# A change to a kernel

A Trainium2 kernel in raw Bass. Each change is traced through the code before it is run; then its result is given, and at the end why.

## The inputs

From the reference program:

~~~python
kernel_name = 'mk_gnn_preln_d4_gnn_r8_7b6047'
~~~

The reference program's inputs, by name, type and shape:

~~~text
x: float32 [6250, 128]
src: int32 [200000]
dst: int32 [200000]
edge_attr_20: float32 [200000, 20]
edge_type_64: int32 [200000]
edge_weight1: float32 [200000, 1]
L0_gnn_W1: float32 [128, 128]
L0_gnn_b1: float32 [128]
L0_gnn_W2: float32 [128, 128]
L0_gnn_b2: float32 [128]
L1_gnn_W_in: float32 [128, 128]
L1_gnn_W_f1: float32 [20, 128]
L1_gnn_b_f1: float32 [128]
L1_gnn_W_f2: float32 [128, 128]
L1_gnn_b_f2: float32 [128]
L1_gnn_W_o1: float32 [128, 128]
L1_gnn_b_o1: float32 [128]
L1_gnn_W_o2: float32 [128, 128]
L1_gnn_b_o2: float32 [128]
L2_gnn_Wl: float32 [128, 128]
L2_gnn_bl: float32 [128]
L2_gnn_Wr: float32 [128, 128]
L2_gnn_br: float32 [128]
L2_gnn_We: float32 [1, 128]
L2_gnn_att: float32 [128]
L2_gnn_bias_out: float32 [128]
L2_gnn_bn_gamma: float32 [128]
L2_gnn_bn_beta: float32 [128]
L3_gnn_rel_embed_weight: float32 [64, 128]
L3_gnn_W: float32 [128, 128]
~~~

## The kernel

This version passes the check below. Parts that the changes do not touch are left out, as marked.

~~~python
from contextlib import ExitStack
import concourse.bass as bass
from concourse import mybir
F32 = mybir.dt.float32
BF16 = mybir.dt.bfloat16
I32 = mybir.dt.int32
ALU = mybir.AluOpType
ACT = mybir.ActivationFunctionType
AX = mybir.AxisListType.X
P = 128
NODES = 6250
D = 128
# ... lines 13 to 16 left out
WIN = (NODES + P - 1) // P
WP = WIN + 1
LAST = NODES - (WIN - 1) * P
KG = 4
GE = KG * P
U = 4
NG = (EDGES // GE + 1 + WIN + U - 1) // U * U
T = 10
NCH = (EDGES + GE + P * T - 1) // (P * T)
J = NCH * T
# ... lines 27 to 29 left out
RW = 4
C_WT, C_SRC, C_DST, C_TYPE = 0, 1, 2, 3
TURNS = NG // (2 * U)
MW = 132
PACK = 9
M_SRC, M_DST, M_TYPE, M_BASE = 128, 129, 130, 131
# ... lines 36 to 49 left out
class Since:
    def __init__(self):
        self.counts = {}
# ... lines 53 to 57 left out
    def passed(self, n, *sems):
        for sem in sems:
            self.counts[sem.name] = self(sem) + n
def program(nc, x, src, dst, attr, etype, weight, W1, b1, W2, b2, W_in, W_f1, b_f1, W_f2, b_f2,
            W_o1, b_o1, W_o2, b_o2, Wl, bl, Wr, br, We, att, bias_out, bn_g, bn_b, rel, WT3, out):
    since = Since()
    top = ExitStack()
    def sb(stack, name, shape, dt=F32):
        return stack.enter_context(nc.sbuf_tensor(name, shape, dt))
    def pb(stack, name, shape, dt=F32):
        return stack.enter_context(nc.psum_tensor(name, shape, dt))
    def sem(name, stack=top):
# ... lines 70 to 72 left out
    with top:
# ... lines 74 to 88 left out
        iota_b = sb(top, "iota_b", [P, P], BF16)
        iota_f, half_less = sb(top, "iota_f", [P, P]), sb(top, "half_less", [P, WP + 1])
        ident = sb(top, "ident", [P, P])
        ident_b = sb(top, "ident_b", [P, P], BF16)
        own_b, far_b = sb(top, "own_b", [P, P], BF16), sb(top, "far_b", [P, P], BF16)
        before = sb(top, "before", [P, P])
        ones = sb(top, "ones", [P, P])
        ones_b = sb(top, "ones_b", [P, P], BF16)
# ... lines 97 to 102 left out
        weights = {}
        for name, w in dict(W1=W1, W2=W2, W_in=W_in, W_f2=W_f2, W_o1=W_o1, W_o2=W_o2, Wl=Wl, Wr=Wr,
                            WT3=WT3).items():
            weights[name] = sb(top, "w_" + name, [P, D]), w
        w_f1 = sb(top, "w_f1", [RBF, D])
        rows = {}
# ... lines 109 to 117 stand in the diff
        chain = sem("chain")
        linked = [0]
        def link(eng, ins):
            linked[0] += 1
            ins.then_inc(chain, 1)
            eng.wait_ge(chain, linked[0])
        k = Kit()
        k.nc, k.since, k.link, k.chain, k.linked, k.sem, k.sb, k.pb = nc, since, link, chain, linked, sem, sb, pb
# ... lines 126 to 128 left out
        k.iota_b, k.iota_f, k.half_less, k.ident, k.ident_b, k.own_b, k.far_b = iota_b, iota_f, half_less, ident, ident_b, own_b, far_b
        k.pair_lists, k.pair_bases, k.softs, k.wrows, k.gtable = pair_lists, pair_bases, softs, wrows, gtable
        k.before, k.ones, k.ones_b, k.glist, k.gbase = before, ones, ones_b, glist, gbase
        k.gsame = gsame
        k.plan, k.pbase, k.pfresh, k.store = plan, pbase, pfresh, store
        k.count, k.first = ([sb(top, f"{n}{o}", [P, WP]) for o in range(2)] for n in ("count", "first"))
        k.scans = [sb(top, f"scan{i}", [P, WP]) for i in range(2)]
# ... lines 136 to 142 stand in the diff
        k.staging, k.staging_t = staging, staging_t
        k.src_win = k.staging[:, :].bitcast(BF16)[:, 0:J]
        k.src_id, k.src_base = k.staging_t[:, 0:NG], k.staging_t[:, NG:2 * NG]
        k.attr_copied = sem("attr_copied")
        k.xs = sb(top, "xs", [P, WIN, D])
        k.hs = sb(top, "hs", [P, WIN, D])
        k.acc = sb(top, "acc", [P, WP, MW])
        k.near = sb(top, "near", [P, WP, 3 * D], BF16)
        k.stat = [sb(top, f"stat{i}", [P, WIN]) for i in range(2)]
        k.top, k.begun, k.loading = top, sem("begun"), sem("loading")
        k.stage = {n: sem(n) for n in (
            "rel_ready", "onehot_ready", "onehot_turned", "onehotT_ready", "summed", "added",
            "attr_turned", "attrT_ready", "hidden_ready", "size_ready", "exps_ready", "logs_ready", "positive_ready",
            "soft_ready",
            "filter_ready", "far_ready", "message_ready",
# ... lines 158 to 164 stand in the diff
            "normed", "shifted", "high", "freed", "row_made", "row_out")}
        k.moments = staging[:, 0:6 * WIN].rearrange("p (w m) -> p w m", m=6)
        k.loads_in, k.gathered = ([sem(f"{n}{u}") for u in range(2 * U)] for n in ("loads_in", "gathered"))
        k.valid, k.part_row = sb(top, "valid", [P, 1]), sb(top, "valid_i", [P, 1], I32)
        k.group_lists = GroupLists(k, top)
# ... lines 170 to 192 left out
def split3(nc, link, hi, mid, lo, source, rest):
    link(nc.vector.tensor_copy(hi, source))
    link(nc.vector.tensor_tensor(rest, source, hi, ALU.subtract))
    link(nc.vector.tensor_copy(mid, rest))
    link(nc.vector.tensor_tensor(rest, rest, mid, ALU.subtract))
    link(nc.vector.tensor_copy(lo, rest))
def pack_edges(k, kept):
    nc, link, sb = k.nc, k.link, k.sb
# ... lines 201 to 204 left out
    xs, hs, acc, near = k.xs, k.hs, k.acc, k.near
# ... lines 206 to 212 left out
    with ExitStack() as own:
# ... lines 214 to 229 left out
        rest = sb(own, "x_rest", [P, 2, 4 * D])
# ... lines 231 to 233 left out
        made, cast, loaded, rel_in, cleared, packed, rec_out, windowed, signed = (
            sem(n) for n in ("made", "cast", "loaded", "rel_in", "cleared", "packed", "rec_out", "windowed", "signed"))
# ... lines 236 to 238 left out
        def split_weights(eng, done):
# ... lines 240 to 242 left out
            nc_eng.tensor_tensor(wt_rest[:, :], e_wt[:, :], wt_parts[0][:, :], ALU.subtract).then_inc(wt_split, 1)
# ... lines 244 to 246 left out
            nc_eng.tensor_tensor(wt_parts[2][:, :], wt_rest[:, :], wt_parts[1][:, :], ALU.subtract).then_inc(wt_split, 1)
# ... lines 248 to 254 left out
        parts = [(0, 16), (16, 32), (32, WIN - 1)]
        tally_ps, tallies_ps = k.psum[2][0:64, :], k.psum[3][:, 0:64]
        chunks = [slice(0, 393), slice(393, 786), slice(786, 1178), slice(1178, J)]
        assert J == 1570
        def split_pad(t, view):
            pairs = [(t[lo:hi, :], view[lo * J:hi * J].rearrange("(p j) -> p j", p=hi - lo)) for lo, hi in ((0, 112), (112, FULL))]
# ... lines 261 to 267 stand in the diff
                def load_end(i):
                    for to, of in split_pad((ends + [e_wt])[i], flats[i]):
# ... lines 270 to 286 left out
                for i in range(NB):
                    w, n = BLOCKS[i]
                    sp.wait_ge(row_made, i + 1)
                    sp.dma_start(k.table3[w * P:(w + n) * P, :].rearrange("(w p) c -> p w c", p=P), near[:, w:w + n, :]).then_inc(row_out, 16)
                sp.wait_ge(zeroed, 2)
                sp.dma_start(k.table3[WIN * P:WP * P, :], near[:, WIN, :]).then_inc(row_out, 16)
# ... lines 293 to 298 left out
            def _(pool):
# ... lines 300 to 302 left out
                pool.memset(k.ident[:, :], 0.0).then_inc(made, 1)
# ... lines 304 to 314 left out
                for i, col in ((1, C_DST), (0, C_SRC), (2, C_TYPE)):
                    pool.wait_ge(end_in[i], 48)
                    nc.gpsimd.tensor_copy(ri[:, :, col], ends[i][:, :]).then_inc(packed, 1)
                pool.wait_ge(end_in[3], 48)
                nc.gpsimd.tensor_copy(rec[:, :, C_WT], e_wt[:, :]).then_inc(packed, 1)
                for i in range(NB):
                    w, n = BLOCKS[i]
                    pool.wait_ge(normed, i + 1)
                    nc.gpsimd.tensor_copy(near[:, w:w + n, 0:D], hs[:, w:w + n, :]).then_inc(high, 1)
                split_weights(pool, 0)
            @block.scalar
            def _(act):
                for half in range(2):
                    act.dma_start(rel_f[half * NTYPE:(half + 1) * NTYPE, :], k.rel).then_inc(rel_in, 16)
                for t, w in k.weights.values():
                    act.dma_start(t[:, :], w).then_inc(loaded, 16)
                for t, b in k.rows.values():
                    act.dma_start(t[:, :], b.rearrange("(a n) -> a n", a=1)).then_inc(loaded, 16)
                for t, b in k.wide.values():
                    b = b if len(b.shape) == 2 else b.rearrange("(a n) -> a n", a=1)
# ... lines 335 to 340 stand in the diff
                act.wait_ge(rooted, 3)
                for i in range(NB):
                    w, n = BLOCKS[i]
                    for v in range(w, w + n):
                        last = nc.scalar.activation(hs[:, v, :], xs[:, v, :], ACT.Relu, bias=shift[:, v:v + 1], scale=root[:, v:v + 1])
                    last.then_inc(normed, 1)
                for part in ATTR_PARTS:
                    act.dma_start(k.eattr[part, :], k.attr[part, :]).then_inc(k.attr_copied, 16)
# ... lines 349 to 353 left out
                act.wait_ge(loaded, 16 * n_loads)
            @block.tensor
            def _(pe):
# ... lines 357 to 361 left out
                nc.tensor.matmul(k.psum[1][:, 0:2], k.ones[:, :], dropped[:, :], start=True, stop=True).then_inc(turned_up, 1)
# ... lines 363 to 373 left out
            def _(dve):
                dve.wait_ge(spaced, 1)
                nc.vector.tensor_scalar(ends[1][tail], ends[1][tail], P - 1, WIN * P, ALU.bitwise_and, ALU.bitwise_or).then_inc(cleared, 1)
                nc.vector.memset(xs[:, WIN - 1, :], 0.0).then_inc(zeroed, 1)
                dve.wait_ge(spaced, 2)
                nc.vector.tensor_scalar(ends[0][tail], ends[0][tail], P - 1, WIN * P, ALU.bitwise_and, ALU.bitwise_or).then_inc(cleared, 1)
# ... lines 380 to 382 left out
                nc.vector.memset(near[:, WIN, :], 0.0).then_inc(zeroed, 1)
# ... lines 384 to 389 left out
                nc.vector.tensor_copy(k.ident_b[:, :], k.ident[:, :]).then_inc(cast, 1)
# ... lines 391 to 436 left out
                for i in range(NB):
# ... lines 438 to 441 left out
                    hi, mid, lo = (near[:, w:w + n, p * D:(p + 1) * D] for p in range(3))
# ... lines 443 to 468 left out
        part, part_to = sb(own, "part", [P, T, RW]), sb(own, "part_to", [P, T], I32)
# ... lines 470 to 579 left out
        sb = lambda name, shape, dt=F32: k.sb(own, "lists_" + name, shape, dt)
# ... lines 581 to 600 left out
        k, nc, link = self.k, self.k.nc, self.k.link
# ... lines 602 to 639 left out
        k, nc, link = self.k, self.k.nc, self.k.link
# ... lines 641 to 661 left out
    nc, xs, hs, acc = k.nc, k.xs, k.hs, k.acc
# ... lines 663 to 670 left out
        sb = lambda name, shape: k.sb(own, "sum_" + name, shape)
        total, total_t, hidden_t = (sb(n, [P, 2, 4 * D]) for n in ("total", "total_t", "hidden_t"))
        col, wide = sb("b1", [P, 1]), sb("b2", [P, D])
        W1, W2 = k.weights["W1"][0], k.weights["W2"][0]
        turn_ps, lift_ps, out_ps = k.psum[0:2], k.psum[2:4], k.psum[4:6]
# ... lines 676 to 759 left out
        total_t, col = k.sb(own, "lift_t", [P, 2, 4 * D]), k.sb(own, "lift_b", [P, 1])
# ... lines 761 to 817 left out
        wide = k.sb(own, "add_b", [P, D])
        out_ps = k.psum[4:6]
# ... lines 820 to 856 left out
    nc, xs, hs, st = k.nc, k.xs, k.hs, k.moments
# ... lines 858 to 862 left out
        sb = lambda name, shape, dt=F32: k.sb(own, f"{near_W}_{name}", shape, dt)
        mean2, gap, var, root, shift = (sb(n, [P, WIN]) for n in ("mean2", "gap", "var", "root", "shift"))
        fresh_t, rest, dots = (k.acc[:, :, :].rearrange("p w c -> p (w c)")[:, i * 8 * D:(i + 1) * 8 * D].rearrange("p (b c) -> p b c", b=b)
                               for i, b in enumerate((2, 2, 8)))
        wide = {b: sb("wide_" + b, [P, D]) for b in biases}
# ... lines 868 to 987 left out
    sems = [*k.stage.values(), *k.rows_in]
# ... lines 989 to 998 left out
    def turn(self):
        self.kept = {}
# ... lines 1001 to 1006 left out
class Stages:
    def __init__(self, k, leads):
        self.sems = [k.stage[name] for name in leads]
        self.lead = dict(zip([sem.name for sem in self.sems], leads.values()))
        assert not any(k.since(sem) for sem in self.sems)
        k.since.passed(1, *self.sems)
    def start(self, eng, *sems):
        for sem in sems:
            eng.sem_inc(sem, CREDIT - self.lead[sem.name])
    def wait(self, eng, now, sem, g, a, behind=0):
        eng.wait_ge(sem, now(g, a - behind + 1 + CREDIT - self.lead[sem.name]))
# ... lines 1018 to 1042 left out
def skewed(eng, *stages, counts=None, turn=U, total=NG, exact=False, first=None):
    most = max(lead for lead, _ in stages)
    for n in range(-most, 0):
        for lead, stage in stages:
            if n + lead >= 0:
                stage(0, n + lead)
    if first:
        first()
    whole = (total - 2 * turn) // turn * turn if exact else total
    with eng.Fori(0, whole, turn) as g:
        if counts:
            counts.turn()
        for u in range(turn):
            for lead, stage in stages:
                stage(g, u + lead)
    for n in range(whole, total):
        for lead, stage in stages:
            if n + lead < total:
                stage(0, n + lead)
# ... lines 1062 to 1068 left out
        place, engines=[eng.engine], min_val=least, max_val=most,
# ... lines 1070 to 1082 left out
def pair_group(eng, k, o, n):
    return numbers(k, eng, k.plan[o][0:1, 1, bass.ds(n, 1)], NGA, 1)[0]
# ... lines 1085 to 1088 left out
def slot_of(group, slots=2 * U):
    return (group + (slots - 1)) & (slots - 1)
def sum_targets(k):
    nc = k.nc
    LOAD, SENT, FREE = 10, 3, 0
    FETCH, HOT, SUM, ADD = 6, 2, 1, 0
    TAKE, ATTR, HIDDEN, POSITIVE, SOFT, STORE = 10, 7, 6, 5, 1, 0
    S, H = 2 * U, U
    stages = Stages(k, dict(rel_ready=HOT, onehot_ready=HOT, summed=SUM, added=ADD, kept=ADD, attr_turned=ATTR, attrT_ready=ATTR,
                            hidden_ready=HIDDEN, size_ready=HIDDEN, exps_ready=HIDDEN, logs_ready=HIDDEN, positive_ready=POSITIVE,
                            soft_ready=SOFT))
# ... lines 1100 to 1102 left out
    wait, start = stages.wait, stages.start
    loads_in, gathered = k.loads_in, k.gathered
    s_load, s_gather = [k.since(x) for x in loads_in], [k.since(x) for x in gathered]
    with ExitStack() as own:
        sb = lambda name, shape, dt=F32: k.sb(own, "t_" + name, shape, dt)
        plan, base, same = k.plan[0], k.pbase[0], k.pfresh[0]
# ... lines 1109 to 1114 left out
        rows, ends, rel = sb("rows", [P, S, KG, RW]), sb("ends", [P, S, KG, RW]), sb("rel", [P, H, KG])
        hot, cur = sb("hot", [P, H, KG, P], BF16), sb("cur", [P, U, D])
        mine, pos = sb("mine", [P, J], BF16), sb("pos", [P, J])
        pos_i = pos[:, :].bitcast(I32)
        far = k.near[:, 0:S * KG, :]
# ... lines 1120 to 1125 left out
        rest = k.near[:, S * KG:WIN, :].rearrange("p w c -> p (w c)").bitcast(F32)
        soft = rest[:, 0:U * GE].rearrange("p (u c) -> p u c", u=U)
# ... lines 1128 to 1133 left out
        def slot_count(now, g, a, each, base=0):
# ... lines 1135 to 1138 left out
        with nc.Block() as block:
# ... lines 1140 to 1186 left out
            def _(dve):
# ... lines 1188 to 1210 left out
                def one_hot(g, a):
                    u, h = a % S, a % H
                    dve.wait_ge(ends_in[u], slot_count(now, g, a, 16))
                    wait(dve, now, summed, g, a, H)
                    nc.vector.tensor_scalar(rel[:, h, :], ends[:, u, :, C_DST].bitcast(I32), base[:, bass.ds(g + a, 1)],
                                            None, ALU.subtract).then_inc(rel_ready, 1)
                    wait(dve, now, rel_ready, g, a)
                    for q in range(KG):
                        last = nc.vector.tensor_scalar(hot[:, h, q, :], k.iota_b[:, :], rel[:, h, q:q + 1], None, ALU.is_equal)
                    last.then_inc(onehot_ready, 1)
# ... lines 1221 to 1227 left out
                def rank(g, a):
                    w, phase = bass.ds(g + a // S * S, 1), a % S
                    part = slice(0, half) if phase < 5 else slice(half, J)
# ... lines 1231 to 1265 left out
            def _(act):
# ... lines 1267 to 1274 left out
                def load(g, a):
# ... lines 1276 to 1327 left out
            def _(pe):
# ... lines 1329 to 1334 left out
                def total(g, a):
                    group = pair_group(pe, k, 0, g + a)
                    slot = slot_of(group) * KG
# ... lines 1338 to 1366 left out
def sum_messages(k):
    nc, o = k.nc, 1
    LOAD, HOT, SUM, ADD = 6, 2, 1, 0
    S, H = 2 * U, U
    stages = Stages(k, dict(onehot_ready=HOT, summed=SUM, added=ADD, kept=ADD))
    onehot_ready, summed, added, kept = stages.sems
    wait, start = stages.wait, stages.start
    loads_in, by_pool = k.loads_in, k.gathered
    s_load, s_pool = [k.since(x) for x in loads_in], [k.since(x) for x in by_pool]
    with ExitStack() as own:
        rows, hot = k.sb(own, "m_rows", [P, S, KG, MW]), k.sb(own, "m_hot", [P, H, KG, P])
        cur = k.sb(own, "m_cur", [P, U, D])
        spread = [P, KG, P]
        with nc.Block() as block:
            @block.sync
            def _(sp):
                now = Counts(sp)
                def load(g, a):
# ... lines 1385 to 1393 left out
            def _(pool):
                now = Counts(pool)
                def load(g, a):
# ... lines 1397 to 1403 left out
                for u in range(1, S, 2):
                    pool.wait_ge(by_pool[u], s_pool[u] + len(range(u, NG + LOAD, S)) * 16)
            @block.vector
            def _(dve):
# ... lines 1408 to 1411 left out
                def one_hot(g, a):
                    u = a % S
                    in_sem, since = (by_pool[u], s_pool[u]) if u % 2 else (loads_in[u], s_load[u])
                    dve.wait_ge(in_sem, now(g, since + 16 * (a // S + 1), 16 // S))
                    wait(dve, now, summed, g, a, H)
                    nc.vector.scalar_tensor_tensor(
                        hot[:, a % H, :, :], k.iota_b[:, :].unsqueeze(1).to_broadcast(spread), k.gbase[:, bass.ds(g + a, 1)],
                        rows[:, u, :, M_SRC].bitcast(I32).unsqueeze(2).to_broadcast(spread), ALU.add, ALU.is_equal)\
                        .then_inc(onehot_ready, 1)
                def add(g, a):
# ... lines 1422 to 1425 left out
                    nc.vector.scalar_tensor_tensor(cur[:, u, :], cur[:, (u - 1) % U, :], k.gsame[:, bass.ds(g + a, 1)],
                                                   k.psum[a % 2][:, 0:D], ALU.mult, ALU.add).then_inc(added, 1)
                skewed(dve, (HOT, one_hot), (ADD, add), counts=now, turn=S)
            @block.scalar
            def _(act):
                now = Counts(act)
                start(act, kept)
                def keep(g, a):
# ... lines 1434 to 1438 left out
                    nc.scalar.activation(k.acc[:, w, 0:D], cur[:, a % U, :].unsqueeze(1), ACT.Copy).then_inc(kept, 1)
                skewed(act, (ADD, keep), counts=now, turn=S)
            @block.tensor
            def _(pe):
                now = Counts(pe)
                start(pe, summed)
                def total(g, a):
                    u = a % S
                    wait(pe, now, onehot_ready, g, a)
                    wait(pe, now, added, g, a, 2)
                    for q in range(KG):
                        last = nc.tensor.matmul(k.psum[a % 2][:, 0:D], hot[:, a % H, q, :], rows[:, u, q, 0:D],
                                                start=q == 0, stop=q == KG - 1)
                    last.then_inc(summed, 1)
                skewed(pe, (SUM, total), counts=now, turn=S)
    for u in range(S):
# ... lines 1455 to 1481 stand in the diff
        lists = k.group_lists
        over = lambda g, a: isinstance(g, int) and a > LASTG
        def slot_count(now, g, a, each, base=0):
            return now(g, base + each * (a // S + 1), each // S)
        with nc.Block() as block:
            @block.sync
            def _(sp):
# ... lines 1489 to 1501 left out
                def done(g, a):
                    if over(g, a):
                        return
                    sp.wait_ge(message_ready, pairs_until(sp, k, 0, g + a))
# ... lines 1506 to 1514 left out
            def _(pool):
# ... lines 1516 to 1527 left out
                skewed(pool, (0, scatter), counts=now, turn=S, total=NGA, exact=True)
            @block.vector
            def _(dve):
                now = Counts(dve)
                nc.vector.memset(pad[:, :, :], 0.0).then_inc(padded, 1)
                dve.wait_ge(padded, 1)
# ... lines 1534 to 1581 stand in the diff
                nc.vector.memset(k.gsame[:, 0:1], 0.0)
                nc.vector.memset(k.pfresh[1][:, 0:1], 0.0)
                k.link(dve, nc.vector.tensor_tensor(k.gsame[:, 1:], k.gbase[:, 1:], k.gbase[:, 0:NL - 1], ALU.is_equal))
                k.link(dve, nc.vector.tensor_tensor(k.pfresh[1][:, 1:], k.pbase[1][:, 1:], k.pbase[1][:, 0:NL - 1], ALU.is_equal))
                k.link(dve, nc.vector.tensor_scalar(k.pfresh[1][:, :], k.pfresh[1][:, :], -BIG, BIG, ALU.mult, ALU.add))
# ... lines 1587 to 1593 stand in the diff
                    wait(act, now, message_ready, g, a, S)
                    group_now = pair_group(act, k, 0, g + a)
                    fetch_rows = k.erec[bass.ds(moved + (group_now - 1) * GE, GE), :]
                    act.dma_start(rows[:, u, :, :].rearrange("p q c -> p (q c)"), fetch_rows.rearrange("(p q) c -> p (q c)", q=KG))\
# ... lines 1598 to 1607 stand in the diff
                for i, t in enumerate((lists.gw_i[1], lists.gs_i[1])):
                    act.dma_start(k.lists[1, i, :].rearrange("(p q) -> p q", p=GP), t[:, :]).then_inc(list_out, 16)
                act.dma_start(k.bases[1, :].rearrange("(p q) -> p q", p=GP), lists.gb[1][:, :]).then_inc(list_out, 16)
# ... lines 1611 to 1615 left out
                act.wait_ge(filter_ready, CREDIT + NG)
# ... lines 1617 to 1619 left out
                act.dma_start(k.pbase[1][:, :], k.pair_bases[1, 0:1, :].broadcast_to([P, NL])).then_inc(list_in, 16)
            @block.tensor
# ... lines 1622 to 1652 stand in the diff
def near_rows(pe, k, o, g, ps, hot_t, ready, value, stop=True):
    nc = k.nc
    w = window(pe, k, o, g)
    pe.wait_ge(ready, value)
    for q in range(KG):
        for part in range(3):
# ... lines 1659 to 1661 left out
def gat_edges(k):
    nc, o = k.nc, 0
    LOAD, HERE, WEIGHT, WEIGHED, SENT, FREE = 12, 10, 8, 7, 6, 0
    COLS, KEYS, HOT, NEAR, SCORE, MAX, SUM, ADD = 7, 6, 5, 4, 3, 2, 1, 0
    S, H, R = 2 * U, U, 4 * U
    stages = Stages(k, dict(cols_ready=COLS, keys_spread=KEYS, keys_taken=KEYS, onehotT_ready=HOT, near_ready=NEAR,
                            far_here=HOT, far_taken=SCORE, in1=SCORE, scores=SCORE, spread=MAX, group_max=MAX, exp_in=MAX,
                            carried=MAX, weighed=MAX, shrink=MAX, prob_turned=MAX, prob_ready=SUM, summed=SUM, added=ADD, kept=ADD))
    (cols_ready, keys_spread, keys_taken, onehotT_ready, near_ready, far_here, far_taken, in1, scores, spread, group_max, exp_in, carried, weighed, shrink, prob_turned, prob_ready, summed, added, kept) = stages.sems
    wait, start = stages.wait, stages.start
    records_in, rows_here, rows_free, weights_here = (k.stage[n] for n in ("records_in", "rows_here", "rows_free", "weights_here"))
    We = k.wide["We"][0]
    base, fresh = k.pbase[o], k.pfresh[o]
    XW = D + 2
    with ExitStack() as own:
        sb = lambda name, shape, dt=F32: k.sb(own, "a_" + name, shape, dt)
        rows, rel = sb("rows", [P, R, KG, RW]), sb("rel", [P, S, KG])
        weight = sb("weight", [P, S, GE], BF16)
        keys, hot_t = sb("keys", [P, 2, GE], BF16), sb("hot_t", [P, H, GE], BF16)
        far = sb("far", [P, S, KG, D + 1])
# ... lines 1682 to 1684 left out
        term, split = term.bitcast(BF16)[:, 0:D], [t.bitcast(BF16)[:, 0:D] for t in split]
# ... lines 1686 to 1688 left out
        gmax, before, bounded, factor = sb("gmax", [P, 1]), sb("before", [P, U]), sb("bounded", [P, U]), sb("factor", [P, U])
# ... lines 1690 to 1692 left out
        near_ps, far_ps, spread_ps, prob_ps, key_ps, sum_ps = k.psum[0], k.psum[1], k.psum[2:4], k.psum[4], k.psum[5], k.psum[6:8]
        top_half = lambda col: col.bitcast(BF16)[:, 1:2].to_broadcast([P, P])
        flat = lambda t: t.rearrange("p a c -> p (a c)")
        s_load, s_gather = [k.since(x) for x in loads_in], [k.since(x) for x in gathered]
        def slot_count(now, g, a, each, base=0):
# ... lines 1698 to 1700 left out
        with nc.Block() as block:
            @block.sync
            def _(sp):
# ... lines 1704 to 1706 left out
                def load(g, a):
# ... lines 1708 to 1743 left out
            def _(dve):
# ... lines 1745 to 1759 left out
                def columns(g, a):
                    group = pair_group(dve, k, o, g + a)
                    dve.wait_ge(records_in, in_order(group))
                    row = rows[:, bass.ds(slot_of(group, R), 1), :, C_DST].bitcast(I32)
                    nc.vector.tensor_scalar(rel[:, a % S, :], flat(row), base[:, bass.ds(g + a, 1)], None, ALU.subtract)\
                        .then_inc(cols_ready, 1)
# ... lines 1766 to 1805 left out
            def _(act):
# ... lines 1807 to 1823 left out
                def take_keys(g, a):
                    wait(act, now, keys_spread, g, a)
                    wait(act, now, onehotT_ready, g, a, 2)
                    nc.scalar.activation(keys[:, a % 2, :], key_ps, ACT.Copy).then_inc(keys_taken, 1)
# ... lines 1828 to 1842 left out
                skewed(act, (SCORE, take_far), (SUM, take_prob), (MAX, carry), (MAX, weigh), (KEYS, take_keys), (ADD, keep),
                       counts=now, turn=S)
            @block.tensor
            def _(pe):
                now = Counts(pe)
                start(pe, keys_spread, near_ready, spread, prob_turned, summed)
                def spread_keys(g, a):
                    u = a % S
                    wait(pe, now, cols_ready, g, a)
                    wait(pe, now, keys_taken, g, a, 1)
                    for q in range(KG):
                        last = nc.tensor.matmul(key_ps[:, q * P:(q + 1) * P], top_half(rel[:, u, q:q + 1]), k.ident_b[:, :],
                                                start=True, stop=True)
                    last.then_inc(keys_spread, 1)
                def rows_met(g, a):
                    pair = pair_at(pe, k, o, g + a)
                    w, group = window_in(k, pair), group_in(pair)
                    slot = bass.ds(slot_of(group), 1)
# ... lines 1861 to 1882 left out
                def sums(g, a):
                    b = a % 2
                    slot = bass.ds(slot_of(pair_group(pe, k, o, g + a)), 1)
# ... lines 1886 to 1891 left out
                skewed(pe, (MAX, spreads), (SUM, sums), (KEYS, spread_keys), (NEAR, rows_met), (MAX, turn_prob),
                       counts=now, turn=S)
# ... lines 1894 to 1896 left out
def relation(k):
    nc, o = k.nc, 1
    LOAD, HERE, SENT, FREE = 12, 10, 5, 0
    COLS, KEYS, HOT, NEAR, SCORE, MAX, WEIGH, ADD = 7, 6, 5, 4, 3, 2, 1, 0
    S, H, R = 2 * U, 2 * U, 4 * U
    stages = Stages(k, dict(cols_ready=COLS, keys_spread=KEYS, keys_taken=KEYS, onehotT_ready=HOT, near_ready=NEAR, edge_term=NEAR, edge_dot=SCORE, masked=SCORE, scores=SCORE,
                            onehot_turned=MAX, spread=MAX, group_max=MAX, exp_in=MAX, weighed=MAX, shrink=MAX, prob_ready=WEIGH, summed=WEIGH,
                            added=ADD, kept=ADD))
    (cols_ready, keys_spread, keys_taken, onehotT_ready, near_ready, edge_term, edge_dot, masked, scores, onehot_turned, spread, group_max,
     exp_in, weighed, shrink, prob_ready, summed, added, kept) = stages.sems
    wait, start = stages.wait, stages.start
    records_in, rows_here, rows_free = (k.stage[n] for n in ("records_in", "rows_here", "rows_free"))
    base, fresh = k.pbase[o], k.pfresh[o]
    XW = D + 4
    with ExitStack() as own:
        sb = lambda name, shape, dt=F32: k.sb(own, "r_" + name, shape, dt)
        rows, keys = sb("rows", [P, R, KG, MW - M_SRC], I32), sb("keys", [P, 2, 2, GE], BF16)
        rel, hide, kind = sb("rel", [P, S, KG]), sb("hide", [P, S, KG]), sb("kind", [P, S, KG])
        hot_t, kind_t = sb("hot_t", [P, H, GE], BF16), sb("kind_t", [P, U, GE], BF16)
        far = sb("far", [P, S, KG, XW])
        work, raw, score, peak = sb("work", [P, KG, D]), sb("raw", [P, KG]), sb("score", [P, S, KG]), sb("peak", [P, S])
        gmax, before, factor = sb("gmax", [P, 1]), sb("before", [P, S]), sb("factor", [P, S])
# ... lines 1919 to 1921 left out
        near_ps, sum_ps, peak_ps, key_ps = k.psum[0:2], k.psum[2:4], k.psum[4], k.banks[:, 6:8, :]
        hot_ps = k.psum[5].bitcast(BF16)[:, 0:GE]
        top_half = lambda col: col.bitcast(BF16)[:, 1:2].to_broadcast([P, P])
        flat = lambda t: t.rearrange("p a c -> p (a c)")
        s_load, s_gather = [k.since(x) for x in loads_in], [k.since(x) for x in gathered]
        def slot_count(now, g, a, each, base=0):
# ... lines 1928 to 1970 left out
                def columns(g, a):
                    u, f = a % S, bass.ds(g + a, 1)
                    group = pair_group(dve, k, o, g + a)
                    dve.wait_ge(records_in, in_order(group))
                    row = lambda c: flat(rows[:, bass.ds(slot_of(group, R), 1), :, c - M_SRC])
                    nc.vector.tensor_scalar(rel[:, u, :], row(M_SRC), base[:, f], None, ALU.subtract)
                    nc.vector.tensor_copy(kind[:, u, :], row(M_TYPE)).then_inc(cols_ready, 1)
                    nc.vector.tensor_scalar(hide[:, u, :], row(M_BASE), base[:, f], -BIG, ALU.not_equal, ALU.mult)
# ... lines 1979 to 2029 left out
                def take_keys(g, a):
                    wait(act, now, keys_spread, g, a)
                    wait(act, now, onehotT_ready, g, a, 2)
                    nc.scalar.activation(keys[:, a % 2, :, :], key_ps, ACT.Copy).then_inc(keys_taken, 1)
# ... lines 2034 to 2065 left out
                def spread_keys(g, a):
                    u = a % S
                    wait(pe, now, cols_ready, g, a)
                    wait(pe, now, keys_taken, g, a, 1)
                    for i, col in enumerate((rel, kind)):
                        for q in range(KG):
                            last = nc.tensor.matmul(key_ps[:, i, q * P:(q + 1) * P], top_half(col[:, u, q:q + 1]), k.ident_b[:, :],
                                                    start=True, stop=True)
                    last.then_inc(keys_spread, 1)
                def near(g, a):
                    h, b = a % H, a % 2
                    w = pair_window(pe, k, o, g + a)
                    wait(pe, now, onehotT_ready, g, a)
                    wait(pe, now, scores, g, a, 2)
                    for q in range(KG):
                        span = slice(q * P, (q + 1) * P)
                        for part in range(3):
                            nc.tensor.matmul(near_ps[b][:, span], hot_t[:, h, span], k.near[:, w, part * D:(part + 1) * D]
                                             .rearrange("p a d -> p (a d)"), start=part == 0, stop=False)
                        nc.tensor.matmul(near_ps[b][:, span], kind_t[:, a % U, span], k.rel2[:, 0:D], start=False, stop=False)
                        last = nc.tensor.matmul(near_ps[b][:, span], kind_t[:, a % U, span], k.rel2[:, D:2 * D],
                                                start=False, stop=True)
                    last.then_inc(near_ready, 1)
# ... lines 2089 to 2111 left out
    nc, xs, hs, acc = k.nc, k.xs, k.hs, k.acc
# ... lines 2113 to 2120 left out
    wide = lambda t, n: t[:, :].unsqueeze(1).to_broadcast([P, n, D])
    assert BLOCKS[-1][1] == 1 and all(n == 4 for _, n in BLOCKS[:-1])
    with ExitStack() as own:
        mean, scale, square = k.sb(own, "bn_mean", [P, D]), k.sb(own, "bn_scale", [P, D]), k.sb(own, "bn_square", [P, 2, 4 * D])
# ... lines 2125 to 2212 left out
    nc, xs, hs, st = k.nc, k.xs, k.hs, k.moments
# ... lines 2214 to 2218 left out
        rest = k.sb(own, "plain_rest", [P, 2, 4 * D])
# ... lines 2220 to 2267 left out
    nc, xs, hs, acc, stat = k.nc, k.xs, k.hs, k.acc, k.stat
# ... lines 2269 to 2273 left out
        col, row, top = k.sb(own, "top_col", [P, 1]), k.sb(own, "top_row", [1, 1]), k.sb(own, "top_all", [P, 1])
        turn_sb, low = k.sb(own, "turn_sb", [P, 2, 4 * D]), k.sb(own, "low", [P, 2, 4 * D])
        turn_ps, out_ps = k.psum[2:4], k.psum[4:6]
# ... lines 2277 to 2379 left out
~~~

## The check

Each version is built for the chip and then run in the instruction-level simulator with its race detector on. The run must end, and the outputs must be finite and agree with the reference within bounds. A version can fail by a data race, a semaphore race, a deadlock, NaN or inf, wrong values, a read of memory that it has not written, or a refusal by the build. The simulator fills memory that was never written with NaN and refuses most reads of bytes that still belong to an earlier tile.

## Change 1, to the kernel above

~~~diff
--- before.py
+++ after.py
@@ -109,9 +109,9 @@
         for name, b in dict(b1=b1, b2=b2, b_o1=b_o1, b_o2=b_o2, bl=bl, br=br).items():
             rows[name] = sb(top, "row_" + name, [1, D]), b
         wide = {}
-        for name, b in dict(b_f2=b_f2, We=We, bias_out=bias_out, bn_g=bn_g, bn_b=bn_b).items():
+        for name, b in dict(We=We, bias_out=bias_out, bn_g=bn_g, bn_b=bn_b).items():
             wide[name] = sb(top, "wide_" + name, [P, D]), b
-        bf1, bf2 = sb(top, "bf1", [P, 1]), sb(top, "bf2", [3, GE], BF16)
+        bf1, bf2 = sb(top, "bf1", [P, 1]), sb(top, "bf2", [P, 1])
         rel2 = sb(top, "rel2", [P, 2 * D], BF16)
         part_id, att_col = sb(top, "part_id", [P, 2]), sb(top, "att_col", [P, 1])
         staging, staging_t = sb(top, "staging", [P, TILES * D]), sb(top, "staging_t", [P, TILES * D])
@@ -136,7 +136,7 @@
         k.mixed, k.mixed_i = sb(top, "mixed", [P, 1]), sb(top, "mixed_i", [P, 1], I32)
         k.rel, k.W_f1, k.b_f1 = rel, W_f1, b_f1
         k.weights, k.rows, k.wide, k.w_f1, k.bf1, k.rel2, k.part_id = weights, rows, wide, w_f1, bf1, rel2, part_id
-        k.att, k.att_col = att, att_col
+        k.att, k.att_col, k.b_f2 = att, att_col, b_f2
         k.bf2 = bf2
         k.banks = pb(top, "banks", [P, 8, 512])
         k.psum = [k.banks[:, i, :] for i in range(8)]
@@ -158,7 +158,7 @@
             "edge_term", "near_ready", "in1", "in2", "in3", "edge_dot", "scores", "spread", "group_max", "kept",
             "cols_ready", "carried", "leaned", "keys_spread", "keys_taken", "masked",
             "exp_in", "weighed", "shrink", "prob_turned", "prob_ready",
-            "records_in", "weights_here", "rows_here", "rows_free", "weights_zeroed", "far_here", "far_taken")}
+            "records_in", "weights_here", "rows_here", "rows_free", "weights_zeroed", "far_here", "far_taken", "marked", "product_ready", "message_turned")}
         k.rows_in = [sem(f"rows_in{u}") for u in range(U)]
         k.node = {n: sem("node_" + n) for n in (
             "staged", "turned", "turned_sb", "lifted", "bent", "sized", "multiplied", "based", "renewed", "lists_in", "rooted",
@@ -261,7 +261,7 @@
             pairs.append((t[FULL:FULL + 1, 0:REST], view[FULL * J:FULL * J + REST].rearrange("(a j) -> a j", a=1)))
             return pairs
         flats = [k.src, k.dst, k.etype, k.weight.rearrange("e a -> (e a)")]
-        n_loads = len(k.weights) + len(k.rows) + len(k.wide) + 3
+        n_loads = len(k.weights) + len(k.rows) + len(k.wide) + 4
         with nc.Block() as block:
             @block.sync
             def _(sp):
@@ -335,6 +335,7 @@
                     act.dma_start(t[:, :], b.broadcast_to([P, D])).then_inc(loaded, 16)
                 act.dma_start(k.w_f1[:, :], k.W_f1).then_inc(loaded, 16)
                 act.dma_start(k.bf1[:, :], k.b_f1.rearrange("(n a) -> n a", a=1)).then_inc(loaded, 16)
+                act.dma_start(k.bf2[:, :], k.b_f2.rearrange("(n a) -> n a", a=1)).then_inc(loaded, 16)
                 act.dma_start(k.att_col[:, :], k.att.rearrange("(n a) -> n a", a=1)).then_inc(loaded, 16)
                 act.wait_ge(rooted, 1)
                 nc.scalar.activation(root[:, :], var[:, :], ACT.Sqrt).then_inc(rooted, 1)
@@ -1455,27 +1456,30 @@
         k.since.passed(16 * len(range(u, NG + LOAD, S)), by_pool[u] if u % 2 else loads_in[u])
 def filter_messages(k):
     nc = k.nc
-    HOT, TURN, FILTER, MESSAGE = 5, 4, 1, 0
-    LOAD, SENT, FREE, S = 7, 3, 0, 2 * U
-    stages = Stages(k, dict(rel_ready=HOT, onehot_ready=HOT, onehot_turned=TURN, onehotT_ready=TURN, far_ready=FILTER, filter_ready=FILTER,
-                            carried=MESSAGE, message_ready=MESSAGE + 1))
-    rel_ready, onehot_ready, onehot_turned, onehotT_ready, far_ready, filter_ready, carried, message_ready = stages.sems
+    COLS, HOT, NEAR, PRODUCT, TURN, MESSAGE = 5, 4, 3, 2, 1, 0
+    LOAD, SENT, FREE, S, H = 7, 3, 0, 2 * U, U
+    stages = Stages(k, dict(cols_ready=COLS, keys_spread=COLS, keys_taken=COLS, onehotT_ready=HOT, far_ready=NEAR, filter_ready=NEAR,
+                            carried=PRODUCT, product_ready=PRODUCT, marked=TURN, message_turned=TURN, message_ready=MESSAGE + 1))
+    (cols_ready, keys_spread, keys_taken, onehotT_ready, far_ready, filter_ready, carried, product_ready, marked, message_turned,
+     message_ready) = stages.sems
     wait, start = stages.wait, stages.start
     loads_in, scattered = k.loads_in, k.gathered
     s_load, s_scatter = [k.since(x) for x in loads_in], [k.since(x) for x in scattered]
-    w_f2, b_f2 = k.weights["W_f2"][0], k.wide["b_f2"][0]
+    w_f2 = k.weights["W_f2"][0]
     spare = EP - (LASTG + 1) * GE
     with ExitStack() as own:
         sb = lambda name, shape, dt=F32: k.sb(own, "f_" + name, shape, dt)
         base, group, same = k.pbase[0], sb("group", [P, NL]), sb("same", [P, NL])
         rows, pos = sb("rows", [P, S, KG, RW]), sb("pos", [P, S, KG], I32)
-        rel, hot, hot_t = sb("rel", [P, S, KG]), sb("hot", [P, U, KG, P], BF16), sb("hot_t", [P, U, GE], BF16)
+        rel, keys, hot_t = sb("rel", [P, S, KG]), sb("keys", [P, 2, GE], BF16), sb("hot_t", [P, H, GE], BF16)
+        product = sb("product", [P, 2, GE])
         soft, far = k.store[:, 5 * NL:5 * NL + S * GE].rearrange("p (s c) -> p s c", s=S), sb("far", [P, 2, GE])
         msg = k.hs[:, :, :].rearrange("p w d -> p (w d)")[:, 0:S * KG * MW].rearrange("p (s c) -> p s c", c=MW)
-        rest, split = sb("rest", [3, D]), [sb(f"b_{n}", [3, D], BF16) for n in ("hi", "mid", "lo")]
         pad = k.staging[0:spare // 8, 0:MW].unsqueeze(1)
         pad_i = pad[:, :, :].bitcast(I32)
-        hot_ps, far_ps, filter_ps = k.psum[0].bitcast(BF16)[:, 0:GE], k.psum[4:6], k.psum[6:8]
+        far_ps, filter_ps, out_ps, key_ps = k.psum[0:2], k.psum[2:4], k.psum[4:6], k.psum[6]
+        top_half = lambda col: col.bitcast(BF16)[:, 1:2].to_broadcast([P, P])
+        flat = lambda t: t.rearrange("p a c -> p (a c)")
         rows_in = [k.sem(f"f_rows_in{u}", own) for u in range(S)]
         padded, planned, arrived, freed, listed, list_out, list_in = (
             k.sem("f_" + n, own) for n in ("padded", "planned", "arrived", "freed", "listed", "list_out", "list_in"))
@@ -1534,48 +1538,42 @@
                 nc.vector.memset(pad_i[:, :, M_SRC:M_SRC + 1], NOWHERE)
                 nc.vector.memset(pad_i[:, :, M_BASE:M_BASE + 1], NOWHERE).then_inc(padded, 1)
                 nc.vector.tensor_copy(pad_i[:, :, M_DST:M_DST + 1], k.part_row[0:spare // 8, :].unsqueeze(1)).then_inc(padded, 1)
-                split3(nc, lambda ins: k.link(dve, ins), split[0][:, :], split[1][:, :], split[2][:, :], b_f2[0:3, :], rest[:, :])
-                parts = k.bf2[:, :].rearrange("p (q d) -> p q d", d=D)
-                chosen = lambda i: split[i][:, :].unsqueeze(1).to_broadcast([3, KG, D])
-                k.link(dve, nc.vector.tensor_scalar(parts, chosen(0), k.ident[0:3, 0:1], None, ALU.mult))
-                for i in (1, 2):
-                    k.link(dve, nc.vector.scalar_tensor_tensor(parts, chosen(i), k.ident[0:3, i:i + 1], parts, ALU.mult, ALU.add))
                 k.link(dve, nc.vector.memset(far[:, :, :], 0.0))
-                k.link(dve, nc.vector.memset(msg[:, :, :], 0.0))
                 dve.wait_ge(planned, 16)
                 nc.vector.memset(same[:, 0:1], 0.0)
                 k.link(dve, nc.vector.tensor_tensor(same[:, 1:], group[:, 1:], group[:, 0:NL - 1], ALU.is_equal))
-                start(dve, rel_ready, onehot_ready, carried, message_ready)
-                def one_hot(g, a):
-                    u, s = a % U, a % S
+                start(dve, cols_ready, onehotT_ready, carried, product_ready, marked)
+                def columns(g, a):
+                    s = a % S
                     dve.wait_ge(rows_in[s], slot_count(now, g, a, 32))
                     nc.vector.tensor_scalar(rel[:, s, :], rows[:, s, :, C_DST].bitcast(I32), base[:, bass.ds(g + a, 1)], None,
-                                            ALU.subtract).then_inc(rel_ready, 1)
-                    wait(dve, now, rel_ready, g, a)
-                    wait(dve, now, onehot_turned, g, a, U)
-                    for q in range(KG):
-                        last = nc.vector.tensor_scalar(hot[:, u, q, :], k.iota_b[:, :], rel[:, s, q:q + 1], None, ALU.is_equal)
-                    last.then_inc(onehot_ready, 1)
-                def message(g, a):
-                    s, b = a % S, a % 2
+                                            ALU.subtract).then_inc(cols_ready, 1)
+                def one_hot(g, a):
+                    wait(dve, now, keys_taken, g, a)
+                    wait(dve, now, far_ready, g, a, H)
+                    nc.vector.tensor_scalar(hot_t[:, a % H, :], keys[:, a % 2, :], k.part_id[:, 0:1], None, ALU.is_equal)\
+                        .then_inc(onehotT_ready, 1)
+                def multiply(g, a):
+                    b = a % 2
+                    wait(dve, now, far_ready, g, a)
+                    wait(dve, now, carried, g, a, 1)
+                    nc.vector.scalar_tensor_tensor(far[:, b, :], far[:, 1 - b, :], same[:, bass.ds(g + a, 1)], far_ps[b],
+                                                   ALU.mult, ALU.add).then_inc(carried, 1)
+                    wait(dve, now, filter_ready, g, a)
+                    wait(dve, now, message_turned, g, a, 2)
+                    wait(dve, now, carried, g, a)
+                    nc.vector.scalar_tensor_tensor(product[:, b, :], filter_ps[b], k.bf2[:, :], far[:, b, :], ALU.add, ALU.mult)\
+                        .then_inc(product_ready, 1)
+                def mark(g, a):
+                    s = a % S
                     group_now = pair_group(dve, k, 0, g + a)
                     slot = slot_of(group_now) * KG
                     dve.wait_ge(freed, in_order(group_now))
-                    wait(dve, now, message_ready, g, a, 1)
+                    wait(dve, now, marked, g, a, 1)
                     nc.vector.tensor_copy(msg[:, bass.ds(slot, KG), M_SRC:M_SRC + 3].bitcast(I32), rows[:, s, :, C_SRC:C_SRC + 3].bitcast(I32))
                     nc.vector.tensor_scalar(msg[:, bass.ds(slot, KG), M_BASE:M_BASE + 1].bitcast(I32), rows[:, s, :, C_SRC:C_SRC + 1].bitcast(I32),
-                                            (1 << 18) - P, None, ALU.bitwise_and)
-                    wait(dve, now, far_ready, g, a)
-                    nc.vector.scalar_tensor_tensor(far[:, b, :], far[:, 1 - b, :], same[:, bass.ds(g + a, 1)], far_ps[b],
-                                                   ALU.mult, ALU.add).then_inc(carried, 1)
-                    wait(dve, now, filter_ready, g, a)
-                    wait(dve, now, carried, g, a)
-                    for q in range(KG):
-                        span = slice(q * D, (q + 1) * D)
-                        last = nc.vector.scalar_tensor_tensor(msg[:, bass.ds(slot + q, 1), 0:D].rearrange("p a d -> p (a d)"), filter_ps[b][:, span],
-                                                              rows[:, s, q, C_WT:C_WT + 1], far[:, b, span], ALU.mult, ALU.mult)
-                    last.then_inc(message_ready, 1)
-                skewed(dve, (HOT, one_hot), (MESSAGE, message), counts=now, turn=S)
+                                            (1 << 18) - P, None, ALU.bitwise_and).then_inc(marked, 1)
+                skewed(dve, (COLS, columns), (PRODUCT, multiply), (HOT, one_hot), (TURN, mark), counts=now, turn=S)
                 lists.of_groups(dve, 1).then_inc(listed, 1)
                 lists.of_pairs(dve, 1).then_inc(listed, 1)
                 dve.wait_ge(list_in, 64)
@@ -1587,7 +1585,7 @@
             @block.scalar
             def _(act):
                 now = Counts(act)
-                start(act, onehotT_ready)
+                start(act, keys_taken, message_ready)
                 moved = act.snap(act.value_load(k.mixed_i[0:1, 0:1], min_val=0, max_val=1) * EP)
                 def load(g, a):
                     u = a % S
@@ -1598,10 +1596,21 @@
                         .then_inc(rows_in[u], 16)
                     act.dma_start(soft[:, u, :], k.softs[bass.ds(group_now, 1), :, :].rearrange("a p c -> p (a c)"))\
                         .then_inc(rows_in[u], 16)
-                def turn(g, a):
-                    wait(act, now, onehot_turned, g, a)
-                    nc.scalar.activation(hot_t[:, a % U, :], hot_ps, ACT.Copy).then_inc(onehotT_ready, 1)
-                skewed(act, (TURN, turn), (LOAD, load), counts=now, turn=S)
+                def take_keys(g, a):
+                    wait(act, now, keys_spread, g, a)
+                    wait(act, now, onehotT_ready, g, a, 2)
+                    nc.scalar.activation(keys[:, a % 2, :], key_ps, ACT.Copy).then_inc(keys_taken, 1)
+                def message(g, a):
+                    s, b = a % S, a % 2
+                    slot = slot_of(pair_group(act, k, 0, g + a)) * KG
+                    wait(act, now, message_turned, g, a)
+                    wait(act, now, marked, g, a)
+                    wait(act, now, message_ready, g, a, 1)
+                    for q in range(KG):
+                        last = nc.scalar.activation(msg[:, bass.ds(slot + q, 1), 0:D].rearrange("p a d -> p (a d)"),
+                                                    out_ps[b][:, q * D:(q + 1) * D], ACT.Copy, scale=rows[:, s, q, C_WT:C_WT + 1])
+                    last.then_inc(message_ready, 1)
+                skewed(act, (MESSAGE, message), (COLS, take_keys), (LOAD, load), counts=now, turn=S)
                 for u in range(S):
                     act.wait_ge(rows_in[u], 32 * len(range(u, NG + LOAD, S)))
                 act.wait_ge(listed, 1)
@@ -1622,31 +1631,33 @@
             def _(pe):
                 now = Counts(pe)
                 pe.wait_ge(planned, 16)
-                start(pe, onehot_turned, far_ready, filter_ready)
-                def turn(g, a):
-                    wait(pe, now, onehot_ready, g, a)
-                    wait(pe, now, onehotT_ready, g, a, 1)
+                start(pe, keys_spread, far_ready, filter_ready, message_turned)
+                def spread_keys(g, a):
+                    wait(pe, now, cols_ready, g, a)
+                    wait(pe, now, keys_taken, g, a, 1)
                     for q in range(KG):
-                        last = nc.tensor.transpose(hot_ps[:, q * P:(q + 1) * P], hot[:, a % U, q, :], k.ident_b[:, :])
-                    last.then_inc(onehot_turned, 1)
-                def filters(g, a):
-                    u, b, s = a % U, a % 2, a % S
+                        last = nc.tensor.matmul(key_ps[:, q * P:(q + 1) * P], top_half(rel[:, a % S, q:q + 1]), k.ident_b[:, :],
+                                                start=True, stop=True)
+                    last.then_inc(keys_spread, 1)
+                def near(g, a):
+                    b, s = a % 2, a % S
                     w = pair_window(pe, k, 0, g + a)
-                    wait(pe, now, message_ready, g, a, 2)
+                    wait(pe, now, product_ready, g, a, 2)
                     wait(pe, now, onehotT_ready, g, a)
-                    for q in range(KG):
-                        span = slice(q * P, (q + 1) * P)
-                        for part in range(3):
-                            last = nc.tensor.matmul(far_ps[b][:, span], hot_t[:, u, span], k.near[:, w, part * D:(part + 1) * D]
-                                                    .rearrange("p a d -> p (a d)"), start=part == 0, stop=part == 2)
+                    for part in range(3):
+                        last = nc.tensor.matmul(far_ps[b], flat(k.near[:, w, part * D:(part + 1) * D]), hot_t[:, a % H, :],
+                                                start=part == 0, stop=part == 2)
                     last.then_inc(far_ready, 1)
                     pe.wait_ge(rows_in[s], slot_count(now, g, a, 32))
-                    nc.tensor.matmul(filter_ps[b], k.ones_b[0:3, :], k.bf2[:, :], start=True, stop=False, skip_group_check=True)
+                    nc.tensor.matmul(filter_ps[b], w_f2[:, :], soft[:, s, :], start=True, stop=True).then_inc(filter_ready, 1)
+                def turn(g, a):
+                    b = a % 2
+                    wait(pe, now, product_ready, g, a)
+                    wait(pe, now, message_ready, g, a, 2)
                     for q in range(KG):
-                        last = nc.tensor.matmul(filter_ps[b][:, q * D:(q + 1) * D], soft[:, s, q * P:(q + 1) * P], w_f2[:, :],
-                                                start=False, stop=q == KG - 1, skip_group_check=True)
-                    last.then_inc(filter_ready, 1)
-                skewed(pe, (TURN, turn), (FILTER, filters), counts=now, turn=S)
+                        last = nc.tensor.transpose(out_ps[b][:, q * P:(q + 1) * P], product[:, b, q * P:(q + 1) * P], k.ident[:, :])
+                    last.then_inc(message_turned, 1)
+                skewed(pe, (NEAR, near), (COLS, spread_keys), (TURN, turn), counts=now, turn=S)
     for u in range(S):
         k.since.passed(16 * len(range(u, LASTG + 1, S)), loads_in[u])
         k.since.passed(16 * KG * len(range(u, LASTG + 1, S)), scattered[u])
~~~

### Trace

1. The diff, hunk by hunk.
   - `wide` loses `b_f2`. `bf2` goes from `[3, GE]` bf16 to `[P, 1]` fp32.
   - `k.b_f2` is set.
   - `k.stage` gains `marked`, `product_ready`, `message_turned`.
   - `n_loads` ends in `+ 4`, and one DMA fills `k.bf2`.
   - `filter_messages`: new leads and semaphores, `keys`, `product`, and banks 0-1 far, 2-3 filter, 4-5 out, 6 key. `hot`, `rest`, `split` go.
   - DVE: the bias split and the `msg` memset go; stages become `columns`, `multiply`, `one_hot`, `mark`.
   - ACT: `turn` becomes `take_keys` plus `message`.
   - PE: stages become `near`, `spread_keys`, `turn`.

2. Bias load. Does `act.wait_ge(loaded, 16 * n_loads)` still match? `wide` has one entry fewer and there is one new DMA, so the sum is unchanged, and four single loads now stand there (`w_f1`, `bf1`, `bf2`, `att_col`). The view `"(n a) -> n a"` on 128 values gives `[128, 1]`, as for `b_f1`. `bf2` is written in `pack_edges`, before `filter_messages` reads it. Counts match.

3. Space. Removed per partition: 512 + 1020 + 4096 + 512 + 768 bytes. Added: `keys` 2048 and `product` 4096. The total falls by 764 bytes.

4. The algebra. `near` gives far_ps[d, e] from lhsT `near[node, d]` and rhs `hot_t[node, e]`, 512 fp32 columns, one bank. The filter uses lhsT `w_f2[hid, d]`, rhs `soft[hid, e]`. `product` = (filter + bias[d]) * far, with bias per partition. `turn` transposes each 128-block, and `message` scales by `rows[:, s, q, C_WT]`, per edge. The column order q*P + p agrees in `keys`, `soft` and the transposes. The old bias was added to the filter before the multiplication, so the value is the same.

5. One-hot exactness. `top_half` truncates fp32 to bf16. Values 0..127 are exact; values of 128 and above stay at least 128, and negative values stay negative. Every match with `part_id[:, 0:1]` is therefore right, provided column 0 holds the partition index. The lines that fill it are left out.

6. Operands. `multiply` has one PSUM tensor input in each instruction, with `[P,1]` scalars; the Trainium skill's PSUM page allows one. The transpose is fp32 into fp32 PSUM. ACT writes `msg` in SBUF from PSUM with a pointer scale, which the ScalarE page permits. `key_ps` takes four start/stop matmuls in one bank: each start clears bits only, and nothing accumulates.

7. Semaphore starts. DVE starts `cols_ready`, `onehotT_ready`, `carried`, `product_ready`, `marked`; ACT starts `keys_taken`, `message_ready`; PE starts `keys_spread`, `far_ready`, `filter_ready`, `message_turned`. Eleven in `Stages`, each started once and incremented by its starter. A stage with lead L runs NG + L times from CREDIT - L. `filter_ready` ends at CREDIT - 3 + NG + 3 = CREDIT + NG, which `act.wait_ge(filter_ready, CREDIT + NG)` wants. `message_ready` keeps lead 1 with the stage at 0, as before, so the SP side sees the same values.

8. Deadlock? In trip n:
   - DVE: columns(n+5), multiply(n+2), one_hot(n+4), mark(n+1).
   - ACT: message(n), take_keys(n+5), load(n+7).
   - PE: near(n+3), spread_keys(n+5), turn(n+1).
   
   multiply(n+2) needs far_ready(n+2) and message_turned(n), both PE trip n-1. one_hot(n+4) needs take_keys(n+4), ACT trip n-1. near(n+3) needs product_ready(n+1) and onehotT_ready(n+3), DVE trip n-1. spread_keys(n+5) needs columns from DVE trip n, its first stage, whose rows were loaded at ACT trip n-2. message(n) needs turn(n) from PE trip n-1 and mark(n) from DVE trip n-1. take_keys(n+5) needs spread_keys of the same trip, which needs only earlier ACT work and columns. No cycle. At n=-7 load(0) waits for message_ready at CREDIT - 8, met by the start. In the last trip (n=NG-1) take_keys(NG+4) needs onehotT_ready(NG+2), made in a DVE trip before the last.

9. Reuse of buffers.
   - far_ps/filter_ps[b]: near(a) waits for product_ready(a-2), which follows both DVE reads.
   - key_ps: spread_keys(a) waits for keys_taken(a-1). `keys[a%2]`: take_keys waits for onehotT_ready(a-2).
   - `hot_t`, 4 slots: far_ready(a-4). `product[b]`: message_turned(a-2). out_ps[b]: message_ready(a-2).
   - `rel`, 8 slots: columns(a+8) has no wait on PE, but DVE had already run one_hot(a), which waited for keys_taken(a), hence spread_keys(a).
   - `far[b]`: overwritten at a after product(a-2) is known done through far_ready(a), and after carried(a-1).
   - `rows`/`soft`, 8 slots: load(a+8) waits for message_ready(a), which follows marked(a) and, through message_turned and product_ready, filter_ready(a).
   
   Each cross-engine PSUM reuse has a wait.

10. The removed `msg` memset. Does any byte go unwritten? MW = 132: `message` writes 0..127, `mark` 128..130 and 131. Scatter is gated by message_ready, and message(a) waits for marked(a). All 132 columns are set first.

11. `msg` split over two engines. Could ACT write a slot that a scatter still reads? `mark` waits for `freed` of that group, and ACT waits for marked. Pairs of one group write in order: `marked` behind 1, `message_ready` behind 1. DVE and ACT columns are disjoint.

12. The extra mark(NG). Lead 1 makes `mark` touch pair 440, past the old message range. Could that pair carry the last scattered group and race with its scatter? J = 1570 bounds EDGES near 200000, so there are about 391 groups and 49 windows, at most 439 pairs; NG = 440. Pair 439 is then already padding, and the earlier version wrote `msg` for it after the same `freed` wait. Pair 440 would be further padding of the same sort. The plan's fill lines are left out, so this stays a small residue.

13. Other removed waits. `far` is still zeroed through `link`, and `same` is made after `planned`. ACT's use of `pair_group` was already present in `load`. `near` as stationary operand keeps the register offset it had as moving operand; the Trainium skill names no bar to that.

14. Weighing. No printed line shows a fault. The riskiest access is ACT's write of `msg[..., 0:D]` beside DVE's marks and the scatter; against the slot's earlier scatter it is closed by `wait(act, now, marked, g, a)` following `dve.wait_ge(freed, in_order(group_now))`. The residues are the unseen plan padding and `part_id`. The forecast is that the version passes.

Verdict before the run: it passes the check (chance of passing: 83 in 100).

### Result

The version passed the check. It also gave the right result on a Trainium2 chip.

## Why change 1 passed

A near version failed with a data race:

~~~text
RaceCondition: Single-core race (core 0)
WRITE(hs) without proper synchronization with prior op READ(hs) that updates gathered0 to 3152, but this WRITE only waited on gathered0 >= 3136. The prior op is SDMA packets on SWDGE queue 0 (qPoolDynamic) engines 0,1,2,3,4,5,6,7,8,9,10,11,12,13,14,15 (#1568 on engine 0).
Prior Instruction I-13239 :  PL DMACopy out=[dt.float32@message_records_set:[[132, 200960], [1, 132]]] in=[dt.float32@hs_set:[[6272, 128], [1, 132]], dt.int32@f_pos_set:[[32, 128], [1, 1]], R[Pool_last_index_13237]] queue=qPoolDynamic mode=Copy oob_is_err=True cce_op=AluOpType.bypass single_packet=False ant_dge_precooked=False  update:S[gathered0]+=16
[cut]
~~~

From that version to this one:

~~~diff
--- before.py
+++ after.py
@@ -1460,5 +1460,5 @@
     LOAD, SENT, FREE, S, H = 7, 3, 0, 2 * U, U
     stages = Stages(k, dict(cols_ready=COLS, keys_spread=COLS, keys_taken=COLS, onehotT_ready=HOT, far_ready=NEAR, filter_ready=NEAR,
-                            carried=PRODUCT, product_ready=PRODUCT, marked=TURN, message_turned=TURN, message_ready=MESSAGE))
+                            carried=PRODUCT, product_ready=PRODUCT, marked=TURN, message_turned=TURN, message_ready=MESSAGE + 1))
     (cols_ready, keys_spread, keys_taken, onehotT_ready, far_ready, filter_ready, carried, product_ready, marked, message_turned,
      message_ready) = stages.sems
~~~

The riskiest place is the release of a group's `msg` rows (in `hs`) to the scatter. SP waits by a count outside `stages.wait`: `sp.wait_ge(message_ready, pairs_until(sp, k, 0, g + a))`. The body of `pairs_until` is left out and unchanged. The old code declared `message_ready` with lead `MESSAGE + 1`, though the stage that raised it ran at lead 0, so `start` added CREDIT - 1, and the count must suit that start.

The change moves the increments to ACT but keeps `message_ready=MESSAGE + 1`. `message`, at lead 0, raises it from CREDIT - 1, so SP still releases a group only after its last pair.

The near version declares `message_ready=MESSAGE`. The credit is then CREDIT, one higher. The waits made by `wait` move with it, but the SP wait does not, so it is met one pair early. The scatter then reads `hs` while that group's last pair is still to be written. The message fits: a WRITE(hs) had waited on `gathered0 >= 3136`, while the unordered scatter raises it to 3152, 16 more, one scatter DMA. The writer is cut off; likely it is `message` or `mark` of that last pair.

The rule comes from the code: a credit must match every wait that counts from it.

The trace in hindsight. The forecast was right. Step 7 decided it: lead 1 with the stage at 0 keeps the SP values unchanged. Its reach was short, since it did not say that a lower lead would release the scatter early. That it rests on the unprinted `pairs_until` was not marked.

Step 7 is false in "A stage with lead L runs NG + L times from CREDIT - L" for `message_ready`: its lead is 1, but `message` runs NG times, ending at CREDIT - 1 + NG.

Step 12's "NG = 440" does not follow from J = 1570 alone, which allows up to 200448 edges and so 391 + 1 + 49 + 3 = 444; with the 200000 edges of the inputs it is right. Steps 5 and 12 also rest on the left-out `part_id` and plan lines; the pass settles both doubts for this input.

To carry over. When a stage moves to another engine or lead, list the waits that bypass the shared `wait` helper, such as a precomputed count, and check that the declared lead still gives the starting credit they assume.
